# A change to a kernel

A Trainium2 kernel in raw Bass. Each change is traced through the code before it is run; then its result is given, and at the end why.

## The inputs

The reference program's inputs, by name, type and shape:

~~~text
x: float32 [8, 256, 256]
ctx_2048: float32 [8, 64, 256]
mask_BxS2_ik0: int32 [8, 64]
mask_BxS2_bf1: bool [8, 64]
L0_xattn_Wq: float32 [256, 256]
L0_xattn_bq: float32 [256]
L0_xattn_Wk: float32 [256, 256]
L0_xattn_bk: float32 [256]
L0_xattn_Wv: float32 [256, 256]
L0_xattn_bv: float32 [256]
L0_xattn_Wo: float32 [256, 256]
L0_xattn_bo: float32 [256]
L0_xattn_ln_gamma: float32 [256]
L0_xattn_ln_beta: float32 [256]
L0_xattn_residual_scale: float32 []
L0_ffn_gate_weight: float32 [128, 256]
L0_ffn_gate_up_proj: float32 [48, 192, 256]
L0_ffn_down_proj: float32 [48, 256, 96]
L0_ffn_old_to_new: int32 [128]
L1_xattn_Wq: float32 [256, 256]
L1_xattn_Wk: float32 [256, 64]
L1_xattn_Wv: float32 [256, 64]
L1_xattn_Wo: float32 [256, 256]
L1_ffn_router_gate: float32 [8, 256]
L1_ffn_expert_gate_up: float32 [8, 256, 256]
L1_ffn_expert_down: float32 [8, 128, 256]
~~~

## The kernel

This version passes the check below. Parts that the changes do not touch are left out, as marked.

~~~python
from contextlib import ExitStack
import concourse.bass as bass
import numpy as np
from concourse import mybir
F32, BF16, F32R = mybir.dt.float32, mybir.dt.bfloat16, mybir.dt.float32r
I32, U32, U8 = mybir.dt.int32, mybir.dt.uint32, mybir.dt.uint8
ALU = mybir.AluOpType
ACT = mybir.ActivationFunctionType
AX = mybir.AxisListType
P = 128
BATCH, SEQ, D = 8, 256, 256
CTX = 64
HEADS, DH = 16, 16
TOKENS = BATCH * SEQ
KC = D // P
ST = SEQ // P
# ... lines 17 to 25 left out
E1, INTER1 = 8, 128
# ... lines 27 to 34 left out
def constants():
# ... lines 36 to 46 left out
    c[:, C_E8:C_E8 + E1] = np.arange(E1)
# ... lines 48 to 67 left out
def at_least(eng, sem, value):
    if not isinstance(value, int) or value > 0:
        eng.wait_ge(sem, value)
def build(nc, t, out):
    with ExitStack() as ctx:
# ... lines 73 to 80 left out
        def hold(eng, s, value):
            if isinstance(value, int):
# ... lines 83 to 90 left out
        out_v = out.rearrange("(b j p) d -> b p j d", j=ST, p=P)
# ... lines 92 to 138 left out
        delta = sb("delta", [P, ST, D])
# ... lines 140 to 191 left out
        gu1_low = [v.rearrange("p (k s i) -> p k s i", k=KC, s=2)
                   for v in [late_r[:, HALF * ST * D + NE * e:HALF * ST * D + NE * e + NE] for e in range(E1 - 2)]
                   + [y_a_r[:, NE * e:NE * e + NE] for e in range(2)]]
        down1_low = [xb[:, D * e:D * e + D] for xb in (xb_a_r, xb_b_r) for e in range(E1 // 2)]
        gu1, gu1_high = (h[:].rearrange("p j q c e -> p (j q c e)").bitcast(F32)[:, 0:E1 * NE]
                         .rearrange("p (e k s i) -> p e k s i", e=E1, k=KC, s=2) for h in (hit, hit_r))
        down1, down1_high = (h[:].rearrange("p q c e -> p (q c e)").bitcast(F32)[:, 0:E1 * D]
                             .rearrange("p (e d) -> p e d", e=E1) for h in (place, place_r))
        weight_parts = [(gu1[:, e], gu1_high[:, e], gu1_low[e]) for e in range(E1)] \
            + [(down1[:, e], down1_high[:, e], down1_low[e]) for e in range(E1)]
        late_parts = weight_parts[E1 - 2:E1]
        early_parts = weight_parts[:E1 - 2] + weight_parts[E1:]
        gate1 = sb("gate1", [P, KC, E1])
# ... lines 205 to 215 left out
        logit1 = sb("logit1", [P, ST, E1])
# ... lines 217 to 219 left out
        chosen = sb("chosen", [P, 2, ST, E1])
        chosen_w = sb("chosen_w", [P, 2, ST, E1])
        share_c = sb("share_c", [P, ST, E1])
# ... lines 223 to 225 left out
        o_rows = delta
        banks = [ctx.enter_context(nc.psum_tensor(f"bank{k}", [P, 512], F32)) for k in range(8)]
        S = {}
        for n in ("ctx_in", "cst_in", "kv_w_in", "q_w_in", "bias_in", "route_in", "l1_w_in", "x_in", "zero_out",
# ... lines 230 to 240 left out
                  "gu0_mm", "silu0_set", "act0_set", "y_mm", "yv_set", "ya_set", "gate1_in", "bias_q_in",
                  "bias1_in", "mask1_in", "mask_u_in", "mask_b_set", "e1_w_in", "sum_in0", "sum_in1", "x2_set",
                  "k1_set", "s1_mm", "great_set", "sub_set", "soft_set", "soft_T", "softT_set", "x3_set", "h1_T",
                  "hT1_set", "hTr_set", "hT1h_set", "whigh_set", "wlow_set", "wparts_set", "act1h_set", "act1l_set",
                  "l1_mm", "logit1_set", "top1_set", "index1_set", "gap_set", "egap_set", "wsum_set", "w0_set",
                  "w1_set", "chosen_set", "chosen_w_set", "share_set", "gu1_mm", "silu1_set", "act1_set",
                  "down1_mm", "acc_set", "o_out"):
            S[n] = sem(n)
        block = ctx.enter_context(nc.Block())
        @block.sync
        def _(sp):
            sp.dma_start(cT[:], t["ctxT"]).then_inc(S["ctx_in"], 16)
            sp.dma_start(wk0[:], t["wk0"]).then_inc(S["kv_w_in"], 16)
            sp.dma_start(wv0[:], t["wv0"]).then_inc(S["kv_w_in"], 16)
            sp.dma_start(cst[:], t["cst"]).then_inc(S["cst_in"], 16)
            sp.dma_start(x_all[:, 0:ST, :], x_v[0]).then_inc(S["x_in"], 16)
            for n, v in ((wq0, "wq0"), (wo0, "wo0"), (gate0, "gate0")):
                sp.dma_start(n[:], t[v]).then_inc(S["q_w_in"], 16)
            sp.wait_ge(S["x_in"], 16)
            with sp.Fori(1, BATCH) as b:
                sp.dma_start(x_all[:, bass.ds(ST * b, ST), :], x_v[b]).then_inc(S["x_in"], 16)
                sp.wait_ge(S["x_in"], 16 * b + 16)
                sp.sem_inc(held, 1)
            for n, v in ((wq1, "wq1"), (wk1n, "wk1"), (wv1, "wv1"), (wo1, "wo1")):
                sp.dma_start(n[:], t[v]).then_inc(S["l1_w_in"], 16)
            sp.wait_ge(S["place_set"], 1)
            sp.dma_start(rows_d[TOKENS:PADROWS, :], zrow[:]).then_inc(S["zero_out"], 16)
            for k in range(2):
                sp.dma_start(sums_d[k][TOKENS:PADROWS, :], zrow[:, 0:D]).then_inc(S["zero_out"], 16)
            for k in range(TOKENS // P):
                sp.dma_start(sums_d[1][P * k:P * k + P, :], zrow[:, 0:D]).then_inc(S["zero_out"], 16)
            def store_x1(b):
                at_least(sp, S["x1_set"], 2 * b + 2)
                sp.dma_start(sums_v[0][b], x_all[:, bass.ds(ST * b, ST), :]).then_inc(S["x1_out"], 16)
                at_least(sp, S["h_set"], 2 * b + 2)
                sp.dma_start(rows_v[b][:, :, 0:D], h_rows[:]).then_inc(S["h_out"], 16)
            def store_w(b):
                at_least(sp, S["w_set"], 2 * b + 2)
                sp.dma_start(rows_v[b][:, :, D:ROW], w_rows[:]).then_inc(S["w_out"], 16)
            def load_w0(i, h):
                q = TURN * i + h
                at_least(sp, S["gu0_mm"], 2 * (q - TURN + 1))
                sp.dma_start(gu0[h], t["gu0"][q]).then_inc(S[f"w0_ld{h}"], 16)
                at_least(sp, S["y_mm"], 2 * (q - TURN + 1))
                sp.dma_start(down0[h], t["down0"][q]).then_inc(S[f"w0_ld{h}"], 16)
            load_w0(0, 0)
            load_w0(0, 1)
            store_x1(0)
            with sp.Fori(0, BATCH - 1) as i:
                store_x1(i + 1)
                store_w(i)
            store_w(BATCH - 1)
            sp.wait_ge(S["x1_out"], 16 * BATCH)
            sp.wait_ge(S["h_set"], 2 * BATCH)
            load_w0(0, 2)
            def load_w1(e):
                sp.dma_start(gu1[:, e], t["gu1"][:, e]).then_inc(S["e1_w_in"], 16)
                sp.dma_start(down1[:, e], t["down1"][:, e]).then_inc(S["e1_w_in"], 16)
            sp.wait_ge(S["route_done"], 1)
            sp.wait_ge(S["slot_mm"], BATCH)
            sp.wait_ge(S["pv_mm"], 2 * BATCH)
            for h in range(TURN):
                load_w0(1, h)
                if h:
                    load_w1(h - 1)
            sp.dma_start(bias_k[1:7], t["bias_k"][:, None, :].broadcast_to([6, BATCH, HEADS * CTX]))\
                .then_inc(S["bias1_in"], 16)
            for i in range(2, QG // TURN):
                for h in range(TURN):
                    load_w0(i, h)
                    load_w1(TURN * (i - 2) + h + 2)
            sp.wait_ge(S["scatter0"], 16 * NEW // 2)
            sp.wait_ge(S["scatter1"], 16 * NEW // 2)
            sp.wait_ge(S["y_mm"], 2 * QG)
            def load_x(b, half):
                n = b + HALF * half
                sp.dma_start(x_all[:, bass.ds(ST * n, ST), :], sums_v[0][n]).then_inc(S["sum_in0"], 16)
                if half:
                    hold(sp, S["x2_set"], b + 1)
                sp.dma_start(x_add[:, bass.ds(ST * b, ST), :], sums_v[1][n]).then_inc(S["sum_in1"], 16)
# ... lines 321 to 334 stand in the diff
            pool.memset(zrow[:], 0.0).then_inc(S["place_set"], 1)
            pool.memset(lo[:], float(np.exp(-50.0))).then_inc(S["half_set"], 1)
            pool.wait_ge(S["ctx_in"], 16)
            cv = cT[:].rearrange("p k (b c) -> p (k b) c", c=CTX)
            dv = cdup[:].rearrange("p k b a c -> p (k b) a c")
            for a in range(2):
                pool.tensor_copy(dv[:, :, a, :], cv).then_inc(S["cdup_set"], 1)
            for v in v_blk:
                pool.memset(v[:], 0.0).then_inc(S["vblk_zero"], 1)
            pool.memset(slots[:], 0.0).then_inc(S["place_set"], 1)
            pool.memset(slot_b[:], 0.0).then_inc(S["place_set"], 1)
            pool.memset(selsum[:], 0.0).then_inc(S["place_set"], 1)
            pool.memset(ones_b[:], 1.0).then_inc(S["place_set"], 1)
            def rstd(b, mv_set, mv, ve, ve_set, out_, out_set):
                hold(pool, mv_set, 2 * b + 2)
                pool.tensor_scalar(ve[:], mv[:, :, 1], EPS, None, ALU.add).then_inc(ve_set, 1)
                at_least(pool, ve_set, b + 1)
                pool.tensor_tensor(out_[:], ve[:], half[:], ALU.pow).then_inc(out_set, 1)
            def a_rstd(b):
                rstd(b, S["mv_a_set"], mv_a, ve_a, S["ve_a_set"], rstd_a, S["rstd_a_set"])
            def a_keys(b):
                hold(pool, S["s_mm"], 8 * b)
                src = kT[0].rearrange("p m (b c) -> p m b c", c=CTX)
                for a in range(2):
                    head = cst[:, C_HEAD2 + a:C_HEAD2 + a + 1, None].broadcast_to([P, KC, CTX])
                    pool.tensor_tensor(k_blk[:, :, a, :], src[:, :, b, :], head, ALU.mult).then_inc(S["k_set"], 1)
            def b_beta(b):
                hold(pool, S["x1_set"], 2 * b)
                for j in range(ST):
                    pool.tensor_tensor(xbeta[:, j, :], x_all[:, ST * b + j, :], beta[:], ALU.add)\
                        .then_inc(S["xbeta_set"], 1)
            def b_rstd(b):
                hold(pool, S["mv_d_set"], 2 * b + 2)
                pool.tensor_scalar(ve_d[:], mv_d[:, :, 1], rs2[:, 0:1], EPS, ALU.mult, ALU.add)\
                    .then_inc(S["ve_d_set"], 1)
                at_least(pool, S["ve_d_set"], b + 1)
                pool.tensor_tensor(ve_d[:], ve_d[:], half[:], ALU.pow).then_inc(S["pow_d_set"], 1)
                hold(pool, S["pow_d_set"], b + 1)
                pool.tensor_scalar(rstd_d[:], ve_d[:], rs[:, 0:1], None, ALU.mult).then_inc(S["rstd_d_set"], 1)
            def b_rstd2(b):
                rstd(b, S["mv_h_set"], mv_h, ve_h, S["ve_h_set"], rstd_h, S["rstd_h_set"])
            def c_place(part):
                n = QG // 3
                pool.iota(place[:, n * part:n * part + n], [[0, n], [1, CAP], [0, EPG]], base=0, channel_multiplier=0,
                          allow_small_or_imprecise_dtypes=True).then_inc(S["place_set"], 1)
            def body(b, stages=range(5)):
                if 2 in stages:
                    b_rstd2(b - 2)
                if 0 in stages:
                    a_rstd(b)
                    a_keys(b)
                if isinstance(b, int) and b < 3:
                    c_place(b)
                if 1 in stages:
                    b_beta(b - 1)
                    b_rstd(b - 1)
            pool.wait_ge(S["kT_set"], 2)
            pool.wait_ge(S["rs_set"], 2)
            pool.wait_ge(S["half_set"], 2)
            for b in range(0, 5):
                body(b, range(b + 1))
            with pool.Fori(5, BATCH) as b:
                body(b)
            for b in range(BATCH, BATCH + 4):
                body(b, range(b - BATCH + 1, 5))
            pool.wait_ge(S["l1_w_in"], 64)
            wn = wk1n[:].rearrange("p k (g d) -> p (k g) d", d=DH)
            we = wk1[:].rearrange("p k (g h d) -> p (k g) h d", g=GROUPS, d=DH)
            for h in range(HEADS // GROUPS):
                pool.tensor_copy(we[:, :, h, :], wn).then_inc(S["wk1_set"], 1)
            def fetch(i, h, experts):
                q = TURN * i + h
                hold(pool, S["take_set"], q + 1)
                hold(pool, S["xb_T"], q - TURN + 1)
                hold(pool, S["wpick_set"], q - TURN + 1)
                for e in experts:
                    pool.indirect_dma_start(xb[h][:, e, :], None, rows_d,
                                            bass.IndirectOffsetOnAxis(ap=take[h][:, e:e + 1], axis=0))\
                        .then_inc(S[f"gather{h}"], 16)
            def add(i, h, experts):
# ... lines 415 to 436 left out
            with pool.Fori(1, QG // TURN - 1) as i:
# ... lines 438 to 457 left out
            def d1_low(b, e):
                hold(pool, S["act1h_set"], E1 * b + e + 1)
                hold(pool, S["down1_mm"], E1 * b + e - 1)
# ... lines 461 to 481 left out
            with pool.Fori(5, BATCH) as b:
# ... lines 483 to 486 left out
        def _(act):
# ... lines 488 to 567 left out
            with act.Fori(5, BATCH) as b:
# ... lines 569 to 607 left out
            with act.Fori(1, QG // TURN - 1) as i:
# ... lines 609 to 642 left out
            def d1_silu(b, e):
                at_least(act, S["gu1_mm"], E1 * b + e + 1)
                at_least(act, S["act1_set"], E1 * b + e - 1)
# ... lines 646 to 681 left out
            with act.Fori(5, BATCH) as b:
# ... lines 683 to 686 left out
        def _(pe):
# ... lines 688 to 780 left out
            def c_pos(b):
# ... lines 782 to 784 left out
                if not (isinstance(b, int) and b == BATCH - 1):
# ... lines 786 to 852 left out
            with pe.Fori(5, BATCH) as b:
# ... lines 854 to 915 left out
            with pe.Fori(1, QG // TURN - 1) as i:
# ... lines 917 to 967 left out
            def b1_T2(b):
                at_least(pe, S["att_set"], ST * (BATCH + b) + ST)
                if not (isinstance(b, int) and b == BATCH - 1):
# ... lines 971 to 989 left out
            def c1_l(b):
                at_least(pe, S["hTr_set"], b + 1)
                for j in range(ST):
                    for k in range(KC):
                        mm = pe.matmul(banks[3][:, E1 * j:E1 * j + E1], hTr[:, k, P * j:P * j + P], gate1[:, k, :],
                                       start=k == 0, stop=k == KC - 1)
                mm.then_inc(S["l1_mm"], 1)
            def d1_gu(b, e):
                at_least(pe, S["act1_set"], E1 * b + e - 1)
# ... lines 999 to 1006 left out
            def d1_down(b, e):
                at_least(pe, S["act1l_set"], E1 * b + e + 1)
                at_least(pe, S["acc_set"], E1 * b + e)
# ... lines 1010 to 1077 left out
            with pe.Fori(5, BATCH) as b:
# ... lines 1079 to 1082 left out
        def _(dve):
# ... lines 1084 to 1110 left out
            for c in range(4):
                dve.wait_ge(S["v_mm"], c + 1)
                for a in range(2):
# ... lines 1114 to 1116 left out
                    for e in range(2):
                        ins = dve.tensor_tensor(v_blk[0][h, 2 * c + e, :, a, 0:DH], src[:, e, :, a, :],
                                                bias[:, :, a, :], ALU.add)
                    ins.then_inc(S["v_set"], 1)
# ... lines 1121 to 1130 left out
            def a_norm(b):
                at_least(dve, S["rstd_a_set"], b + 1)
                at_least(dve, S["hs_T"], b)
                for j in range(ST):
                    ins = dve.tensor_scalar(hs[:, j, :], x_all[:, ST * b + j, :], mv_a[:, j, 0:1], rstd_a[:, j:j + 1],
                                            ALU.subtract, ALU.mult)
                ins.then_inc(S["hs_set"], 1)
            def b_clip(b, j):
                at_least(dve, S["exp_set"], 4 * b + j + 1)
                v = prob[:, j].rearrange("p m s -> p (m s)")
                dve.tensor_scalar(v, v, hi[:, b:b + 1] if isinstance(b, int) else hi[:, bass.ds(b, 1)], lo[:, 0:1],
# ... lines 1142 to 1200 left out
            def c_sel(b):
# ... lines 1202 to 1206 left out
                if not isinstance(b, int) or b > 0:
# ... lines 1208 to 1242 left out
            def d_slots(b):
# ... lines 1244 to 1248 left out
                col = cst[0:CAP, C_B256 + b:C_B256 + b + 1] if isinstance(b, int) else cst[0:CAP, bass.ds(C_B256 + b, 1)]
# ... lines 1250 to 1295 left out
            with dve.Fori(5, BATCH) as b:
# ... lines 1297 to 1312 left out
            def group(q):
                return slot_i[:, EPG * q:EPG * q + EPG] if isinstance(q, int) else slot_i[:, bass.ds(EPG * q, EPG)]
# ... lines 1315 to 1327 left out
            def x0_T(i, h):
# ... lines 1329 to 1332 left out
                wgt = xb[h][:, :, D + EPG * q:D + EPG * q + EPG] if isinstance(q, int) else \
# ... lines 1334 to 1341 left out
                if not isinstance(q, int) or q + TURN < QG:
# ... lines 1343 to 1370 left out
            with dve.Fori(1, QG // TURN - 1) as i:
# ... lines 1372 to 1398 left out
                dve.tensor_tensor(att[:, j, :].rearrange("p (h d) -> p h d", d=DH), src[:, :, 0:DH],
                                  r[:, :, None].broadcast_to([P, HEADS, DH]), ALU.mult).then_inc(S["att_set"], 1)
            def b1_x3(b):
                at_least(dve, S["o_mm"], BATCH + b + 1)
                x = x_all[:, bass.ds(ST * b, ST), :]
                dve.tensor_tensor(x, x, banks[0][:, :].rearrange("p (j d) -> p j d", d=D), ALU.add)\
                    .then_inc(S["x3_set"], 1)
                hold(dve, S["x3_set"], b + 1)
                for j in range(ST):
                    dve.bn_stats(stat6_h[:, j, :], x_all[:, ST * b + j, :]).then_inc(S["stat_h"], 1)
                hold(dve, S["stat_h"], 2 * (BATCH + b) + 2)
                for j in range(ST):
                    dve.bn_aggr(mv_h[:, j, :], stat6_h[:, j, :]).then_inc(S["mv_h_set"], 1)
            def b1_h(b):
                at_least(dve, S["rstd_h_set"], BATCH + b + 1)
                at_least(dve, S["h1_T"], b)
                for j in range(ST):
                    dve.tensor_scalar(h_rows[:, j, :], x_all[:, ST * b + j, :], mv_h[:, j, 0:1], rstd_h[:, j:j + 1],
                                      ALU.subtract, ALU.mult).then_inc(S["h_set"], 1)
            def c1_top(b):
                at_least(dve, S["l1_mm"], b + 1)
                dve.tensor_copy(logit1[:].rearrange("p j e -> p (j e)"), banks[3][:, 0:ST * E1])\
                    .then_inc(S["logit1_set"], 1)
                hold(dve, S["logit1_set"], b + 1)
                for j in range(ST):
                    dve.max(top1[:, j, :], logit1[:, j, :]).then_inc(S["top1_set"], 1)
                hold(dve, S["top1_set"], 2 * b + 2)
                for j in range(ST):
                    dve.max_index(index1[:, j, :], top1[:, j, :], logit1[:, j, :]).then_inc(S["index1_set"], 1)
                dve.tensor_tensor(gap[:], top1[:, :, 1], top1[:, :, 0], ALU.subtract).then_inc(S["gap_set"], 1)
                at_least(dve, S["index1_set"], 2 * b + 2)
                for n in range(2):
                    dve.tensor_tensor(chosen[:, n], index1[:, :, n:n + 1].broadcast_to([P, ST, E1]),
                                      cst[:, None, C_E8:C_E8 + E1].broadcast_to([P, ST, E1]), ALU.is_equal)\
                        .then_inc(S["chosen_set"], 1)
            def c1_share(b):
                at_least(dve, S["egap_set"], b + 1)
                dve.tensor_scalar(wsum[:], egap[:], 1.0, None, ALU.add).then_inc(S["wsum_set"], 1)
                at_least(dve, S["wsum_set"], b + 1)
                dve.reciprocal(wpair[:, 0, :], wsum[:]).then_inc(S["w0_set"], 1)
                at_least(dve, S["w0_set"], b + 1)
                dve.tensor_tensor(wpair[:, 1, :], wpair[:, 0, :], egap[:], ALU.mult).then_inc(S["w1_set"], 1)
                at_least(dve, S["w1_set"], b + 1)
                at_least(dve, S["chosen_set"], 2 * b + 2)
                for n in range(2):
                    dve.tensor_tensor(chosen_w[:, n], chosen[:, n], wpair[:, n, :, None].broadcast_to([P, ST, E1]),
                                      ALU.mult).then_inc(S["chosen_w_set"], 1)
                at_least(dve, S["chosen_w_set"], 2 * b + 2)
                at_least(dve, S["acc_set"], E1 * b)
                dve.tensor_tensor(share_c[:], chosen_w[:, 0], chosen_w[:, 1], ALU.add).then_inc(S["share_set"], 1)
            def a1_norm(b):
                at_least(dve, S["rstd_a_set"], BATCH + b + 1)
                at_least(dve, S["hs_T"], BATCH + b)
                for j in range(ST):
                    ins = dve.tensor_scalar(hs[:, j, :], x_all[:, ST * b + j, :], mv_a[:, j, 0:1], rstd_a[:, j:j + 1],
                                            ALU.subtract, ALU.mult)
                ins.then_inc(S["hs_set"], 1)
            def d1_hT(b):
                at_least(dve, S["hTr_set"], b + 1)
                at_least(dve, S["gu1_mm"], E1 * b)
                dve.tensor_copy(hT1[:].bitcast(F32R), hTr[:])\
                    .then_inc(S["hT1h_set"], 1)
                at_least(dve, S["hT1h_set"], b + 1)
                dve.tensor_tensor(hT1_low[:].bitcast(F32R), hTr[:], hT1[:], ALU.subtract).then_inc(S["hT1_set"], 1)
            def d1_mul(b, e):
                at_least(dve, S["silu1_set"], E1 * b + e + 1)
                at_least(dve, S["act1l_set"], E1 * b + e - 1)
                dve.tensor_tensor(act1[e % 2][:], silu1[e % 2][:], banks[5 + e % 2][:, SEQ:2 * SEQ], ALU.mult)\
                    .then_inc(S["act1_set"], 1)
                at_least(dve, S["act1_set"], E1 * b + e + 1)
                at_least(dve, S["down1_mm"], E1 * b + e - 1)
                dve.tensor_copy(act1_high[e % 2][:].bitcast(F32R), act1[e % 2][:])\
                    .then_inc(S["act1h_set"], 1)
            def d1_acc(b, e):
                at_least(dve, S["down1_mm"], E1 * b + e + 1)
                at_least(dve, S["acc_set"], E1 * b + e)
                if e == 0:
                    at_least(dve, S["share_set"], b + 1)
                    at_least(dve, S["o_out"], 16 * b)
                for j in range(ST):
# ... lines 1479 to 1484 stand in the diff
                    high = dve.tensor_copy(low.bitcast(F32R), w)
                high.then_inc(S["whigh_set"], 1)
                at_least(dve, S["whigh_set"], 2 if parts is late_parts else 1)
                for w, _, low in parts:
                    rest = dve.tensor_tensor(low.bitcast(F32R), w, low, ALU.subtract)
                rest.then_inc(S["wlow_set"], 1)
                at_least(dve, S["wlow_set"], 2 if parts is late_parts else 1)
                for w, w_high, _ in parts:
                    cut = dve.tensor_copy(w_high.bitcast(F32R), w)
                cut.then_inc(S["wparts_set"], 1)
            def layer1(b, stages=range(5)):
                if 2 in stages:
                    b1_max(b - 2, 0)
                if 3 in stages:
                    c1_top(b - 3)
                if 2 in stages:
                    b1_max(b - 2, 1)
                if 4 in stages:
                    d1_acc(b - 4, 7)
                if 2 in stages:
                    b1_max(b - 2, 2)
                    b1_max(b - 2, 3)
                if 3 in stages:
                    c1_share(b - 3)
                if 0 in stages:
                    a1_stat(b)
                if 3 in stages:
                    d1_mul(b - 3, 0)
                    d1_mul(b - 3, 1)
                if 2 in stages:
                    b1_att(b - 2, 0)
                if 3 in stages:
                    d1_acc(b - 3, 0)
                if 0 in stages:
                    a1_norm(b)
                if 3 in stages:
                    d1_mul(b - 3, 2)
                    d1_acc(b - 3, 1)
                    d1_mul(b - 3, 3)
                if 2 in stages:
                    b1_att(b - 2, 1)
                if 3 in stages:
                    d1_acc(b - 3, 2)
                    d1_mul(b - 3, 4)
                    d1_acc(b - 3, 3)
                    d1_mul(b - 3, 5)
                    d1_acc(b - 3, 4)
                if 2 in stages:
                    b1_x3(b - 2)
                if 3 in stages:
                    d1_mul(b - 3, 6)
                    d1_acc(b - 3, 5)
                if 2 in stages:
                    b1_h(b - 2)
                if 3 in stages:
                    d1_mul(b - 3, 7)
                    d1_acc(b - 3, 6)
                if 2 in stages:
                    d1_hT(b - 2)
            dve.wait_ge(S["e1_w_in"], 2 * 16 * E1)
            dve.wait_ge(S["y_mm"], 2 * QG)
            weights_cut(early_parts)
            for b in range(0, 5):
                layer1(b, range(b + 1))
                if b == 0:
                    dve.wait_ge(S["scatter0"], 16 * NEW // 2)
                    dve.wait_ge(S["scatter1"], 16 * NEW // 2)
                    weights_cut(late_parts)
            with dve.Fori(5, BATCH) as b:
                layer1(b)
            for b in range(BATCH, BATCH + 4):
                layer1(b, range(b - BATCH + 1, 5))
def laid_out(i):
    def chunks(w):
        return np.ascontiguousarray(w.reshape(-1, P, w.shape[-1]).transpose(1, 0, 2))
    def dup(m):
        return np.ascontiguousarray(np.concatenate([m.T, m.T], 0))
    left, rows = position_bias()
    return {
        "x": i["x"].reshape(TOKENS, D),
# ... lines 1565 to 1580 left out
        "gu1": np.ascontiguousarray(i["L1_ffn_expert_gate_up"].reshape(E1, KC, P, INTER1, 2).transpose(2, 0, 1, 4, 3)),
# ... lines 1582 to 1594 left out
~~~

## The check

Each version is built for the chip and then run in the instruction-level simulator with its race detector on. The run must end, and the outputs must be finite and agree with the reference within bounds. A version can fail by a data race, a semaphore race, a deadlock, NaN or inf, wrong values, a read of memory that it has not written, or a refusal by the build. The simulator fills memory that was never written with NaN and refuses most reads of bytes that still belong to an earlier tile.

## Change 1, to the kernel above

~~~diff
--- before.py
+++ after.py
@@ -321,14 +321,20 @@
                 hold(sp, S["sum_in0"], 16 * n + 16)
                 hold(sp, S["sum_in1"], 16 * n + 16)
             def store(b):
+                if isinstance(b, int) and b == BATCH - 1:
+                    for j in range(ST):
+                        sp.wait_ge(S["acc_set"], E1 * b + E1 + j)
+                        sp.dma_start(out_v[b][:, j, :], o_rows[:, j, :]).then_inc(S["o_out"], 16)
+                    return
                 at_least(sp, S["acc_set"], E1 * b + E1)
                 sp.dma_start(out_v[b], o_rows[:]).then_inc(S["o_out"], 16)
             for half in range(2):
                 with sp.Fori(0, HALF) as b:
                     load_x(b, half)
-            with sp.Fori(0, BATCH) as b:
+            with sp.Fori(0, BATCH - 1) as b:
                 store(b)
-            sp.wait_ge(S["o_out"], 16 * BATCH)
+            store(BATCH - 1)
+            sp.wait_ge(S["o_out"], 16 * (BATCH - 1 + ST))
         @block.gpsimd
         def _(pool):
             pool.memset(half[:], -0.5).then_inc(S["half_set"], 1)
@@ -1479,6 +1485,8 @@
                     before = x_all[:, ST * b + j, :] if e == 0 else o_rows[:, j, :]
                     ins = dve.scalar_tensor_tensor(o_rows[:, j, :], banks[7][:, D * j:D * j + D], share_c[:, j, e:e + 1],
                                                    before, ALU.mult, ALU.add)
+                    if j == 0 and isinstance(b, int) and (b, e) == (BATCH - 1, E1 - 1):
+                        ins.then_inc(S["acc_set"], 1)
                 ins.then_inc(S["acc_set"], 1)
             def weights_cut(parts):
                 for w, _, low in parts:
~~~

### Trace

1. The hunks in order.
 - Hunk 1, `store(b)` on the sync queue: for the integer b = BATCH - 1 = 7 it now issues two DMAs, one per j, of `o_rows[:, j, :]` (`o_rows = delta`, [P, ST, D]), each incrementing `o_out` by 16, behind `acc_set` waits. The loop shrinks to `Fori(0, BATCH - 1)`, followed by `store(BATCH - 1)`. The final wait becomes 16 * (8 - 1 + 2) = 144.
 - Hunk 2, `d1_acc` on the Vector queue: for integer (b, e) == (7, 7), the j = 0 instruction gains `.then_inc(S["acc_set"], 1)`.

2. Values of `acc_set`. Each `d1_acc(b, e)` gives 1, on its last j. Before (7, 7) the count is 8*7 + 7 = 63. At (7, 7), j = 0 gives 64 and j = 1 gives 65. The sync waits are E1*7 + 8 + 0 = 64, then 65. The numbers match, provided the increment is traced with integer b = 7.

3. Is (7, 7) called with an integer? `d1_acc(b - 4, 7)` stands under `if 4 in stages`. The last loop is `for b in range(BATCH, BATCH + 4)`, b = 8..11, with stages `range(b - 7, 5)`: 1..4, 2..4, 3..4, 4. At b = 11 stage 4 gives `d1_acc(7, 7)`, integer. Inside `Fori(5, BATCH)`, b - 4 runs 1..3 as an expression, and `isinstance(b, int)` is False there. The condition holds once. If the Fori variable traced as an int the old `isinstance` uses would fail likewise; `cst[0:CAP, bass.ds(C_B256 + b, 1)]` is chosen for the non-int.

4. Do other waits on `acc_set` get disturbed by the additional count? `d1_down(b, e)` waits `E1 * b + e`, at most 63 for (7, 7). `c1_share(b)` waits E1*b, at most 56. `d1_acc(7, 7)` itself waits 63 ahead of its j loop. No printed consumer waits beyond 63 except the store, so 64 arises after all of them.

5. Can 64 be reached by a different increment than j = 0 of (7, 7)? Could j = 1 complete first? Both increments are from one Vector queue, and the Trainium skill's tensor-engine page states that queue is strict FIFO; increments fire at instruction completion. The same engine's successive increments of one semaphore already serve in partial counts, for example `x1_set` or `top1_set`. Prior values: the wait `at_least(dve, S["acc_set"], 63)` precedes j = 0, so all 63 earlier increments have landed. 64 therefore means j = 0 finished.

6. Is a second `then_inc` put on one instruction? At j = 0, `ins` gets one. On j = 1, `ins` is rebound, and the line after the loop, `ins.then_inc(S["acc_set"], 1)`, attaches to j = 1 alone. ST = SEQ // P = 2, so j = 0 is not the last.

7. Does the first half-store race with j = 1? The DMA reads `o_rows[:, 0, :]`, columns 0..255 of each partition; j = 1 reads and writes `o_rows[:, 1, :]`, columns 256..511. Disjoint bytes. Is j = 0's row rewritten later? `d1_acc(7, 7)` is the final stage of the final trip, and no batch 8 exists. The output halves `out_v[7][:, 0, :]` and `[:, 1, :]` are 128 different rows each.

8. The shapes: `out_v` is "b p j d"; `out_v[b][:, j, :]` is [P, D], and `o_rows[:, j, :]` is [P, D]. Both have 128 partitions in dim 0, contiguous last dim.

9. Semaphore `o_out`. For b < 7, `d1_acc(b, 0)` waits `16 * b`: for b = 7, 112, the sum of seven stores. Do the two late DMAs sharing `o_out` spoil that wait? They issue after `acc_set` >= 64, which follows `d1_acc(7, 0)`, itself past 112. Two DMAs in flight share `o_out`, and the DMA page warns that intermediate values do not tell which landed. The only subsequent wait is 144 = 112 + 32, the full sum, so both have landed. No partial wait at 128 remains.

10. Do earlier stores overlap? Store b + 1 requires acc_set 8(b+1)+8, which follows `d1_acc(b + 1, 0)` waiting 16*(b+1). Thus store b is complete first. Trips 0, 3, 6: waits 8, 32, 56; the Fori ends at b = 6, as required. In trip 6 `at_least` takes the expression form and waits 56, satisfied by `d1_acc(6, 7)`.

11. Deadlock: sync waits 64 then 65, both produced without dependence on the first half-store. Vector's remaining work after (7, 7) is nothing. The tensor engine's last waits are at most 63.

12. Weighing: the riskiest access is the sync read of `o_rows[:, 0, :]` while j = 1 still runs; the wait at 64, tied to j = 0's own increment, and disjoint columns close it. The forecast is that the version passes.

Verdict before the run: it passes the check (chance of passing: 95 in 100).

### Result

The version passed the check.

## Why change 1 passed

A near version failed with a data race:

~~~text
RaceCondition: Single-core race (core 0)
READ(delta) without proper synchronization with prior op WRITE(delta) which is DVE instruction #1178, but this READ is only synchronized with DVE instructions through #1177. The current op is SDMA packets on HWDGE queue of SP (qSPDynamicHW) engines 0,1,2,3,4,5,6,7,8,9,10,11,12,13,14,15 (#126 on engine 0).
[cut]
~~~

From that version to this one:

~~~diff
--- before.py
+++ after.py
@@ -332,6 +332,7 @@
                 with sp.Fori(0, HALF) as b:
                     load_x(b, half)
-            with sp.Fori(0, BATCH) as b:
+            with sp.Fori(0, BATCH - 1) as b:
                 store(b)
+            store(BATCH - 1)
             sp.wait_ge(S["o_out"], 16 * (BATCH - 1 + ST))
         @block.gpsimd
~~~

The risk lies in `acc_set` reaching 64 one instruction early. In `d1_acc(7, 7)` the j = 0 instruction now increments it to 64 and j = 1 takes it to 65, so 64 no longer means that the whole of `o_rows` is finished. The batch-7 store must therefore take the branch that waits `E1 * b + E1 + j`: 64 before it reads row j = 0, 65 before row j = 1. That branch needs an integer b, and `store(BATCH - 1)` outside the loop supplies it, with the loop cut to `Fori(0, BATCH - 1)`.

The near version kept `Fori(0, BATCH)`. There b is a loop variable, so batch 7 ran the old line: wait for 64, then read all of `o_rows`. The message reports a READ of delta synchronized with DVE only through #1177, while #1178 writes it. Likely #1177 is the j = 0 write and #1178 the j = 1 write; `o_rows = delta`. The message decides the rule: a DMA read must be ordered after each write it covers. The near version would also gain only 8 * 16 = 128 on `o_out` against a wait for 144, which would hang (not shown).

In this version the two halves read disjoint rows, each behind its own increment, and 7 * 16 + 2 * 16 = 144.

On a chip. No chip run of this version is shown, and a pass in the simulator leaves that open.

The trace in hindsight. The forecast was right. Steps 2, 3 and 7 decided it: the values 64 and 65, the integer call at b = 11, and the disjoint rows. Step 10 has the loop end at b = 6, which is the very line the near version lacked; the trace passed over it briefly and did not say what a loop-variable b = 7 would do. The result settles step 3's open doubt: the near run shows that a Fori b does not take the integer branch, since its READ spanned the unfinished write. The recounts hold: 63 before the last call, waits of 63 and 56 elsewhere, 112 and 144 on `o_out`. No step that the forecast needed is false. Step 5's examples are weak: the printed waits on `x1_set` and `top1_set` fall at whole batches (`2 * b + 2` or `2 * b`), never between the two j, so the step rests on queue order and the wait for 63. Steps 4 and 11 can speak only for the printed waits on `acc_set`, since parts of the other queues are left out.

To carry over. When an extra increment splits a semaphore's last value into two, check that the consumer of that last trip really runs the branch with the new thresholds, here by an integer call outside the Fori, and that the final count matches the DMAs issued.
